# A change to a kernel

A Trainium2 kernel in raw Bass. Each change is traced through the code before it is run; then its result is given, and at the end why.

## The inputs

The reference program's inputs, by name, type and shape:

~~~text
x: float32 [1250, 768]
src: int32 [20000]
dst: int32 [20000]
L0_gnn_W1: float32 [768, 768]
L0_gnn_att_src1: float32 [768]
L0_gnn_att_dst1: float32 [768]
L0_gnn_b1: float32 [768]
L0_gnn_W2: float32 [768, 768]
L0_gnn_att_src2: float32 [768]
L0_gnn_att_dst2: float32 [768]
L0_gnn_b2: float32 [768]
L1_gnn_W1: float32 [768, 2048]
L1_gnn_a1_src: float32 [4, 512]
L1_gnn_a1_dst: float32 [4, 512]
L1_gnn_b1: float32 [2048]
L1_gnn_W2: float32 [2048, 768]
L1_gnn_a2_src: float32 [1, 768]
L1_gnn_a2_dst: float32 [1, 768]
L1_gnn_b2: float32 [768]
~~~

## The kernel

This version passes the check below. Parts that the changes do not touch are left out, as marked.

~~~python
import concourse.bass as bass
from concourse import mybir
from contextlib import ExitStack
N, E, D, HEADS, HID = 1250, 20000, 768, 4, 512
T = 125
NT = N // T
PAIRS = NT // 2
KD = D // 128
# ... lines 9 to 15 stand in the diff
AC = 2 * HEADS
HW0, HW1 = D + 2, HID + 2
NATT = 3 + HEADS
LAST = NATT - 1
def gnn(nc, x, src, dst, W1a, s1a, d1a, b1a, W2a, s2a, d2a, b2a, W1b, s1b, d1b, b1b, W2b, s2b, d2b, b2b, out):
    f32, f32r, bf16, f16 = mybir.dt.float32, mybir.dt.float32r, mybir.dt.bfloat16, mybir.dt.float16
    i32, u16 = mybir.dt.int32, mybir.dt.uint16
    ALU, ACT, AX = mybir.AluOpType, mybir.ActivationFunctionType, mybir.AxisListType
    ctx = ExitStack()
    with ctx:
# ... lines 26 to 35 left out
        mask = sb("mask", [128, 2, N], bf16)
# ... lines 37 to 40 left out
        ring = sb("ring", [128, 2, D], f32)
# ... lines 42 to 45 left out
        arow = sb("arow", [128, N], f32)
        attv = sb("attv", [128, 2, D], f32)
        wb = sb("wb", [128, 2 * KD * (HID + AC) + KH * (D + 2)], f32r)
        stage = sb("stage", [128, 2, D], f32)
        junk = sb("junk", [128, D], f32)
        brow = sb("brow", [128, D], f32)
        ident = sb("ident", [128, 128], f32)
# ... lines 53 to 64 left out
        tab = sb("tab", [1, 3 * NT], i32)
# ... lines 66 to 70 left out
        WA, WB, WC = KD * (D + 2), KD * (HID + AC), KH * (D + 2)
        w0_hi = wb[:, 0:WA].rearrange("p (k f) -> p k f", f=D + 2)
        w0_lo = wb[:, WA:2 * WA].rearrange("p (k f) -> p k f", f=D + 2)
        w1_hi = wb[:, 0:WB].rearrange("p (k f) -> p k f", f=HID + AC)
        w1_lo = wb[:, WB:2 * WB].rearrange("p (k f) -> p k f", f=HID + AC)
        w2_hi = wb[:, 2 * WB:2 * WB + WC].rearrange("p (k f) -> p k f", f=D + 2)
        w2_lo = hb[:, TAIL:TAIL + WC].rearrange("p (k f) -> p k f", f=D + 2)
# ... lines 78 to 99 stand in the diff
        s_oh, s_used, s_self, s_cdone = sem("s_oh"), sem("s_used"), sem("s_self"), sem("s_cdone")
        s_cev, s_mk, s_mst, s_ctr, s_ctev = sem("s_cev"), sem("s_mk"), pair("s_mst"), sem("s_ctr"), sem("s_ctev")
        s_wst, s_att, s_whi, s_wlo, s_wcol, s_wcs, s_hcol = (pair("s_wst"), sem("s_att"), sem("s_whi"), sem("s_wlo"), sem("s_wcol"),
                                                                 sem("s_wcs"), sem("s_hcol"))
        s_nat, s_tr, s_thi, s_tlo, s_tuse = pair("s_nat"), sem("s_tr"), sem("s_thi"), sem("s_tlo"), sem("s_tuse")
# ... lines 105 to 113 left out
        FINAL = (1, LAST)
# ... lines 115 to 122 left out
        def ahead(j): return j > 2 and j != LAST
# ... lines 124 to 131 left out
        def event(key, w, n, k0, c0, width, hi=None, lo=None, att=None, raw=None, ring=True):
# ... lines 133 to 141 left out
        RAW1 = 2 * KD
# ... lines 143 to 161 left out
        def weights_at(chunk, phase, j, i, u, points=(0, 1, 2)):
            at = AT.get((phase, j))
            if isinstance(at, str):
                if 1 in points and u == 1 and not (isinstance(i, int) and i == PAIRS - 1):
                    chunk(at, i, None)
            elif at:
                if not isinstance(i, int):
                    if 1 in points:
                        chunk(at[1], i - 1, u)
                elif at[0 if i == 0 else 2]:
                    for c in [3 * u + point for point in points]:
                        chunk(at[0 if i == 0 else 2], c // 2, c % 2)
# ... lines 174 to 182 left out
        ROUNDS = [(0, 4), (4, 4), (8, 2)]
        NROW = len(ROUNDS)
# ... lines 185 to 188 left out
        def pairs(eng, body, after_first=None, before_last=None):
            body(0)
            if after_first:
                after_first()
            with eng.Fori(1, PAIRS - 1, 1) as i:
                body(i)
            if before_last:
                before_last()
            body(PAIRS - 1)
        def rows(i, u): return bass.ds(i * CP + u * T, T)
        def tile_of(i, u): return bass.ds(2 * i + u, 1)
# ... lines 200 to 207 stand in the diff
                if ev["att"] and isinstance(h, int) and c == 0:
                    vectors(ev)
                g = ev["first"] + c
                if not isinstance(h, int) or not ev["ring"] or (ev["prev"] and not ev["prev"]["ring"]):
                    sp.wait_ge(s_wlo, g)
                elif g >= 2:
                    sp.wait_ge(s_wlo, g - 1)
                rows_ = bass.ds(128 * (ev["k0"] + c), 128)
                sp.dma_start(stage[:, q or 0, 0:w], ev["w"][rows_, ev["c0"]:ev["c0"] + w]).then_inc(s_wst[q or 0], 16)
            def vectors(ev):
                va, vd, g = ev["att"]
                if ev["col_first"]:
                    sp.wait_ge(s_wcol, ev["col_first"])
                for n, v in enumerate((va, vd)):
                    row = v.rearrange("(a f) -> a f", a=1) if g is None else v[g:g + 1, :]
                    w = ev["width"]
                    sp.dma_start(attv[:, n, 0:w], row.broadcast_to([128, w])).then_inc(s_att, 16)
            def bias(j):
                if j:
                    sp.wait_ge(s_oev, og(j - 1) + NT)
                else:
                    sp.wait_ge(s_cdone, NT)
                w = hw(j)
                b = BIAS[j][w * head(j):w * (head(j) + 1)] if head(j) is not None else BIAS[j]
                sp.dma_start(brow[:, 0:w], b.rearrange("(a f) -> a f", a=1).broadcast_to([128, w])).then_inc(s_b, 16)
            def mask_load(j, i, u):
                if not (isinstance(i, int) and j == 0 and i == 0):
                    sp.wait_ge(s_mx, NT * j + 2 * i + u - 1)
                sp.dma_start(mask[0:T, u, :], mask_dram[rows(i, u), :]).then_inc(s_ml[u], 16)
            for c in range(KD):
                chunk("W1a", c // 2, c % 2)
            for t in range(NT):
                sp.wait_ge(s_mk, t + 1)
# ... lines 241 to 246 stand in the diff
                    vectors(EV[at[1]])
            for j in range(NATT):
                def in_h(i):
                    for u in range(2):
                        if ahead(j):
                            mask_load(j, i, u)
                    for u in range(2):
                        weights_at(chunk, "H", j, i, u)
# ... lines 255 to 270 left out
            for u in range(2):
                sp.wait_ge(s_hst[u], 16 * (1 + HEADS) * PAIRS)
                sp.wait_ge(s_xst[u], 16 * 2 * PAIRS)
        @block.gpsimd
        def _(pool):
            g = nc.gpsimd
            g.memset(ident[:, :], 0.0).then_inc(s_iota, 1)
            g.memset(edge[0:NT, 20:30], 1.0).then_inc(s_iota, 1)
            g.memset(ones[:, :], 1.0)
            g.memset(expo[:, :], -0.5)
            g.memset(zeros[:, :], 0.0)
# ... lines 282 to 288 stand in the diff
                            pattern=[[-1, 128]], channel_multiplier=1)
            g.affine_select(out=edge[0:NT, 20:30], in_=edge[0:NT, 20:30], compare_op=ALU.is_gt, fill=0.0, base=0,
                            pattern=[[1, NT]], channel_multiplier=-1).then_inc(s_const, 1)
            def load_tile(srcd, j, i, u):
                t = tb(j) + 2 * i + u
# ... lines 294 to 296 left out
            def h2_load(j, i, u):
                pool.wait_ge(s_hst[u], 16 * (hst(j) + i))
                pool.dma_start(ring[0:T, u, :], h2_dram[rows(i, u), :]).then_inc(s_rl[u], 16)
            def h2_store(j, i, u):
                pool.wait_ge(s_h2ev, h2b(j) + 2 * i + u + 1)
                pool.dma_start(h2_dram[rows(i, u), :], ring[0:T, u, :]).then_inc(s_hst[u], 16)
            for j in range(NATT):
                f = NT * (j == LAST)
                if h_phase(j):
# ... lines 306 to 309 left out
                    more = head(j) is not None and head(j) > 0
# ... lines 311 to 319 left out
                else:
                    for u in range(2):
                        pool.wait_ge(s_hst[u], 16 * (PAIRS if j == 1 else (1 + HEADS) * PAIRS))
                    def split_load(i):
                        for u in range(2):
                            if not (isinstance(i, int) and i == 0):
                                pool.wait_ge(s_split, f + 2 * i + u - 1)
                            pool.dma_start(ring[0:T, u, :], h2_dram[rows(i, u), :]).then_inc(s_rl[u], 16)
                    pairs(pool, split_load)
                    def res_load(i, u):
                        if isinstance(i, int) and i == 0:
                            pool.wait_ge(s_split, f + NT)
                        pool.dma_start(ring[0:T, u, :], (x if j == 1 else x1_dram)[rows(i, u), :]).then_inc(s_rl[u], 16)
# ... lines 333 to 345 left out
        def _(act):
            a = nc.scalar.activation
            def chunk(key, h, q):
# ... lines 349 to 375 left out
            def h_tile(j, i, u):
# ... lines 377 to 380 left out
                if w == D:
                    o = h[0:T, tile_of(i, u), 0:D].rearrange("p a (b f) -> p (a b) f", b=2)
                    a(o, ps_o[0:T, 2 * u:2 * u + 2, 0:HALF], ACT.Copy).then_inc(s_hhi, 1)
                else:
                    o = h[0:T, tile_of(i, u), 0:w].rearrange("p a (b f) -> p (a b) f", b=2)
                    a(o, ps_o[0:T, 2 * u:2 * u + 2, 0:w // 2], ACT.Copy).then_inc(s_hhi, 1)
            def row(j, k):
                rr = NROW * j + k
                t0, n = ROUNDS[k]
                act.wait_ge(s_row, rr + 1)
                a(arow[0:T, T * t0:T * (t0 + n)], ps_h2[0:T, rr % 2, 0:T * n], ACT.Copy).then_inc(s_rev, 1)
            def pair_row(j, i):
                act.wait_ge(s_prow, PAIRS * j + i + 1)
                if not (isinstance(i, int) and i == 0 and j == 0):
                    act.wait_ge(s_arg, NT * (PAIRS * j + i))
                a(prow[0:T, :, :], ps_a[0:T, 0:2 * CP].rearrange("p (a c) -> p a c", a=2), ACT.Copy).then_inc(s_prev, 1)
            def exps(j, i, half):
                for s in range(PAIRS * half, PAIRS * (half + 1)):
                    act.wait_ge(s_arg, NT * (PAIRS * j + i) + s + 1)
                    a(P[0:T, s, :], P[0:T, s, :], ACT.Exp, bias=asc[0:T, 1, s:s + 1]).then_inc(s_exp, 1)
            def p_high(j, i, u):
                p = NT * j + 2 * i + u
                act.wait_ge(s_p, NT * (PAIRS * j + i + 1))
                if not (isinstance(i, int) and i == 0 and j == 0):
                    act.wait_ge(s_agg, p - 1)
                a(p_hi[0:T, u, :, :], P[0:T, :, T * u:T * (u + 1)], ACT.Copy).then_inc(s_phi, 1)
            def evac(j, i, u):
                n = NT * j + 2 * i + u
                if j in FINAL:
                    f = NT * (j == LAST) + 2 * i + u
                    act.wait_ge(s_mean, f + 1)
                    a(junk[0:T, :], nat[0:T, u, :], ACT.Square, bias=col[0:T, u, 3:4], accum_out=col[0:T, u, 4:5])\
                        .then_inc(s_sq, 1)
                elif head(j) is not None:
                    act.wait_ge(s_oev, og(j) + 2 * i + u + 1)
                    a(junk[0:T, 0:HID], nat[0:T, u, 0:HID], ACT.Exp).then_inc(s_eexp, 1)
            def aggregate(j):
# ... lines 418 to 423 left out
                if j == 0:
                    for c in range(KD):
                        chunk("W2a", c // 2, c % 2)
                func = ACT.Relu if j == 0 else ACT.Copy
                def body(i):
                    peeled = isinstance(i, int)
                    more = not (peeled and i == PAIRS - 1)
# ... lines 431 to 436 stand in the diff
                            transposed(tt, before[1], ky(j), func, (0,))
                        if u == 1 and more:
                            exps(j, i + 1, 1)
                        if u == 0 and more:
                            pair_row(j, i + 1)
                        if tt is not None:
                            transposed(tt, before[1], ky(j), func, (1,))
# ... lines 444 to 446 left out
                        if u == 1 and more:
                            p_high(j, i + 1, 0)
                            p_high(j, i + 1, 1)
                pairs(act, body, lambda: free_before_loop("G", j))
                evac(j, PAIRS - 1, 1)
                if j not in FINAL:
                    transposed(tg(j) + NT - 1, 1, ky(j), func)
            def counts_out(t):
                for r, (t0, n) in enumerate(ROUNDS):
# ... lines 456 to 470 stand in the diff
                    if ahead(j):
                        for k in range(3):
                            row(j, k)
                    transposed(tb(j), 0, KD, ACT.Copy)
                    def body(i):
# ... lines 476 to 495 left out
                else:
# ... lines 497 to 502 left out
                    def body(i):
# ... lines 504 to 510 left out
        def _(dve):
            v = nc.vector
            def chunk(key, h, q):
# ... lines 514 to 518 left out
                if ev["att"]:
                    dve.wait_ge(s_att, 32 * (ev["att_first"] + 1))
                    for n in range(2):
# ... lines 522 to 529 left out
                        v.tensor_tensor_reduce(out=junk[:, 0:w], in0=stage[:, u, 0:w], in1=attv[:, n, 0:w], scale=1.0, scalar=0.0,
                                               op0=ALU.mult, op1=ALU.add, accum_out=wct[:, n:n + 1]).then_inc(s_wcol, 1)
                if ev["hi"] is not None:
                    dve.wait_ge(s_whi, ev["hi_first"] + c + 1)
                    ins = v.tensor_tensor(at(ev["lo"], 0, w), stage[:, u, 0:w], at(ev["hi"], 0, w).bitcast(f32), ALU.subtract)
                if ev["att"]:
                    dve.wait_ge(s_wcol, ev["col_first"] + 2 * c + 2)
                    if ev["hi"] is None:
                        to = ev["raw"](c)
                        ins = v.tensor_copy(wc_raw[:, bass.ds(to, 2)], wct[:, :])
                    else:
                        v.tensor_copy(at(ev["hi"], w, w + 2), wct[:, :]).then_inc(s_wcs, 1)
                        dve.wait_ge(s_wcs, ev["own_first"] + c + 1)
                        ins = v.tensor_tensor(at(ev["lo"], w, w + 2), wct[:, :], at(ev["hi"], w, w + 2).bitcast(f32), ALU.subtract)
                ins.then_inc(s_wlo, 1)
            def columns(hi, lo, w, raw, n, last, count):
                dve.wait_ge(s_wlo, done(last))
                r = wc_raw[:, raw:raw + KD * n].rearrange("p (k c) -> p k c", c=n)
                v.tensor_copy(hi[:, :, w:w + n], r).then_inc(s_hcol, 1)
                dve.wait_ge(s_hcol, count + 1)
                v.tensor_tensor(lo[:, :, w:w + n], r, hi[:, :, w:w + n].bitcast(f32), ALU.subtract).then_inc(s_hcol, 1)
# ... lines 551 to 583 left out
            def diag(j, k):
                rr = NROW * j + k
                t0, n = ROUNDS[k]
# ... lines 587 to 597 left out
            def maxes(j, i, u):
                n = NT * j + 2 * i + u
                if isinstance(i, int) and i == 0 and u == 0:
                    dve.wait_ge(s_rev, NROW * (j + 1))
                dve.wait_ge(s_ml[u], 16 * (PAIRS * j + i + 1))
                v.memset(started[0:T, u:u + 1], 0.0)
                v.tensor_tensor_reduce(out=mask[0:T, u, :], in0=arow[0:T, :], in1=mask[0:T, u, :],
                                       scale=1.0, scalar=NEG, op0=ALU.add, op1=ALU.max,
                                       accum_out=mtile[0:T, u:u + 1]).then_inc(s_mx, 1)
                if ahead(j):
                    dve.wait_ge(s_mx, n + 1)
                    v.tensor_copy(M[0:T, tile_of(i, u)], mtile[0:T, u:u + 1]).then_inc(s_mcol, 1)
            def pair_cols(j, i):
                n = 4 * (PAIRS * j + i)
                two = bass.ds(2 * i, 2)
                if ahead(j):
                    dve.wait_ge(s_mcol, NT * (j - 3) + 2 * i + 2)
                    mx = M[0:T, two]
                else:
                    dve.wait_ge(s_mx, NT * j + 2 * i + 2)
                    mx = mtile[0:T, :]
                ad = ad_of(j)[:, two]
                v.tensor_tensor(pc[0:T, 0, :], ad, mx, ALU.add).then_inc(s_pc, 1)
                dve.wait_ge(s_pc, n + 1)
                v.scalar_tensor_tensor(out=pc[0:T, 1, :], in0=pc[0:T, 0, :], scalar=SLOPE, in1=pc[0:T, 0, :], op0=ALU.mult, op1=ALU.max)\
                    .then_inc(s_pc, 1)
                dve.wait_ge(s_pc, n + 2)
                v.tensor_tensor(pc[0:T, 2, :], ad, pc[0:T, 1, :], ALU.subtract).then_inc(s_pc, 1)
                v.scalar_tensor_tensor(out=pc[0:T, 3, :], in0=ad, scalar=SLOPE, in1=pc[0:T, 1, :], op0=ALU.mult, op1=ALU.subtract)\
                    .then_inc(s_pc, 1)
            def pair_diag(j, i):
                n = PAIRS * j + i
                dve.wait_ge(s_pc, 4 * n + 4)
                if isinstance(i, int) and i == 0:
                    dve.wait_ge(s_row, NROW * (j + 1))
                else:
                    dve.wait_ge(s_plo, NT * j + 2 * i)
                v.tensor_tensor(flatP[0:T, 0:2 * CP].rearrange("p (n c) -> p n c", c=T),
                                ident[0:T, 0:T].unsqueeze(1).broadcast_to([T, 4, T]),
                                pc[0:T, 2:4, :].rearrange("p a c -> p (a c)").unsqueeze(2).broadcast_to([T, 4, T]), ALU.mult)\
                    .then_inc(s_pdiag, 1)
            def args(j, i, half):
                if half == 0:
                    if isinstance(i, int) and i == 0:
                        dve.wait_ge(s_as, j + 1)
                    dve.wait_ge(s_prev, PAIRS * j + i + 1)
                for s in range(PAIRS * half, PAIRS * (half + 1)):
                    v.scalar_tensor_tensor(out=P[0:T, s, :], in0=prow[0:T, 0, :], scalar=asc[0:T, 0, s:s + 1],
                                           in1=prow[0:T, 1, :], op0=ALU.add, op1=ALU.max).then_inc(s_arg, 1)
            def counts(j, i, half):
                for s in range(PAIRS * half, PAIRS * (half + 1)):
                    dve.wait_ge(s_exp, NT * (PAIRS * j + i) + s + 1)
                    v.scalar_tensor_tensor(out=P[0:T, s, :], in0=P[0:T, s, :], scalar=1.0,
                                           in1=CT3[0:T, s, bass.ds(i * CP, CP)], op0=ALU.min, op1=ALU.mult).then_inc(s_p, 1)
            def p_low(j, i, u):
                p = NT * j + 2 * i + u
                dve.wait_ge(s_phi, p + 1)
                v.tensor_tensor(p_lo[0:T, u, :, :], P[0:T, :, T * u:T * (u + 1)], p_hi[0:T, u, :, :].bitcast(f32),
                                ALU.subtract).then_inc(s_plo, 1)
            def norm(j, i, u):
# ... lines 658 to 673 left out
                v.scalar_tensor_tensor(out=v3(nat[0:T, u, 0:2 * w]), in0=ps_o[0:T, 2 * u:2 * u + 2, 0:w], scalar=col[0:T, u, 1:2],
                                       in1=v3(brow[0:T, 0:2 * w]), op0=ALU.mult, op1=ALU.add).then_inc(s_oev, 1)
            def stage1(j, i, u):
                norm(j, i, u)
                if j in FINAL:
                    f = NT * (j == LAST) + 2 * i + u
                    dve.wait_ge(s_oev, og(j) + 2 * i + u + 1)
                    dve.wait_ge(s_rl[u], 16 * (rl_final(j) + i + 1))
                    v.scalar_tensor_tensor(out=nat[0:T, u, :], in0=nat[0:T, u, :], scalar=1.0, in1=ring[0:T, u, :],
                                           op0=ALU.mult, op1=ALU.add, accum_out=col[0:T, u, 2:3]).then_inc(s_sum, 1)
                    dve.wait_ge(s_sum, f + 1)
                    v.tensor_scalar(col[0:T, u, 3:4], col[0:T, u, 2:3], -1.0 / D, None, ALU.mult).then_inc(s_mean, 1)
            def stage2(j, i, u):
                if j in FINAL:
                    f = NT * (j == LAST) + 2 * i + u
                    dve.wait_ge(s_sq, f + 1)
                    v.tensor_scalar(col[0:T, u, 5:6], col[0:T, u, 4:5], 1.0 / D, EPS, ALU.mult, ALU.add).then_inc(s_var, 1)
                elif head(j) is not None:
                    e = NT * (j - 2) + 2 * i + u
                    dve.wait_ge(s_eexp, e + 1)
                    v.tensor_scalar(junk[0:T, 0:HID], junk[0:T, 0:HID], 1.0, -1.0, ALU.min, ALU.add).then_inc(s_emin, 1)
                    dve.wait_ge(s_emin, e + 1)
                    v.scalar_tensor_tensor(out=nat[0:T, u, 0:HID], in0=nat[0:T, u, 0:HID], scalar=0.0, in1=junk[0:T, 0:HID],
                                           op0=ALU.max, op1=ALU.add).then_inc(s_y, 1)
# ... lines 698 to 700 left out
            def stage4(j, i, u):
                if j in FINAL:
                    f = NT * (j == LAST) + 2 * i + u
                    dve.wait_ge(s_pow, f + 1)
                    v.tensor_scalar(nat[0:T, u, :], nat[0:T, u, :], col[0:T, u, 3:4], rstd[0:T, u:u + 1], ALU.add, ALU.mult)\
                        .then_inc(s_fin, 1)
                    return
                t = tg(j) + 2 * i + u
                dve.wait_ge(s_tuse, t + 1)
                a_cols(j, "G", i, u)
                if head(j):
                    dve.wait_ge(s_rl[u], 16 * (rl_head(j) + i + 1))
                    r3 = ring[0:T, u, :].rearrange("p (b f) -> p b f", b=2)
                    v.tensor_tensor(r3, r3, ps_h2[0:T, :, 0:HALF], ALU.add).then_inc(s_h2ev, 1)
                else:
                    if not (isinstance(i, int) and i == 0 and j == 0):
                        dve.wait_ge(s_hst[u], 16 * (hst(j) + i))
                    v.tensor_copy(ring[0:T, u, :].rearrange("p (b f) -> p b f", b=2), ps_h2[0:T, :, 0:HALF])\
                        .then_inc(s_h2ev, 1)
            def aggregate(j):
                if not ahead(j):
                    scaled(j)
                    maxes(j, 0, 0)
                    maxes(j, 0, 1)
                    pair_cols(j, 0)
                    pair_diag(j, 0)
                    args(j, 0, 0)
                    args(j, 0, 1)
                    counts(j, 0, 0)
# ... lines 730 to 738 stand in the diff
                    columns(w0_hi, w0_lo, D, 0, 2, "W2a", 0)
                def body(i):
                    peeled = isinstance(i, int)
# ... lines 742 to 747 stand in the diff
                            stage4(j, *before2)
                        if u == 0 and more and not ahead(j):
                            maxes(j, i + 1, 0)
                        if has:
                            stage2(j, *before)
                        if u == 1 and more:
                            args(j, i + 1, 1)
# ... lines 755 to 764 left out
                        if has:
                            stage3(j, *before, (1,))
                        weights_at(chunk, "G", j, i, u, (1,))
                        if u == 0 and more:
                            args(j, i + 1, 0)
                            counts(j, i + 1, 0)
                        if u == 1 and more:
# ... lines 772 to 793 stand in the diff
            v.tensor_tensor(ed(30, 40), ed(30, 40), ed(40, 50), ALU.mult).then_inc(s_prep, 1)
            dve.wait_ge(s_prep, 3)
# ... lines 796 to 808 stand in the diff
            dve.wait_ge(s_prep, 7)
            v.tensor_tensor(ed(16, 17, NT), ed(15, 16, NT), ed(14, 15, NT), ALU.subtract).then_inc(s_prep, 1)
            dve.wait_ge(s_tabps, 1)
            v.tensor_copy(edge[0:1, 20:30], ps_a[0:1, 192:192 + NT])
# ... lines 813 to 819 stand in the diff
            v.memset(h0_hi[0:T, :, D:D + 2].bitcast(f32), 1.0)
            v.memset(h0_lo[0:T, :, D:D + 2].bitcast(f32), 0.0).then_inc(s_ones, 1)
            dve.wait_ge(s_tab, 1)
            def from_counts(t):
# ... lines 824 to 845 stand in the diff
            for j in range(NATT):
                if h_phase(j):
                    if ahead(j):
                        for k in range(3):
                            diag(j, k)
                        scaled(j)
                    if j == 2:
                        dve.wait_ge(s_agg, 2 * NT)
                        v.memset(h1_hi[0:T, :, HID:HID + 2].bitcast(f32), 1.0)
                        v.memset(h1_lo[0:T, :, HID:HID + 2].bitcast(f32), 0.0).then_inc(s_ones, 1)
                    low(tb(j), 0, KD, False)
                    def body(i):
# ... lines 858 to 888 left out
                else:
# ... lines 890 to 896 left out
                    def body(i):
                        for u in range(2):
                            dve.wait_ge(s_hhi, hh(j) + 2 * i + u + 1)
                            h = lambda t: t[0:T, tile_of(i, u), 0:D].rearrange("p a f -> p (a f)")
                            v.tensor_tensor(h(h0_lo), ring[0:T, u, :], h(h0_hi).bitcast(f32), ALU.subtract).then_inc(s_split, 1)
# ... lines 902 to 904 left out
        def _(pe):
            mm = nc.tensor.matmul
            def transposes(t, u, K, ready, r):
                n = K // 2
                if r == 0:
# ... lines 910 to 915 stand in the diff
                ins.then_inc(s_tr, 1)
            def product(o, K, u, w_hi, w_lo, parts, between={}):
                for k in range(K):
                    for a_, b_, st, sp_ in ((tr_hi, w_hi, k == 0, False), (tr_hi, w_lo, False, False), (tr_lo, w_hi, False, k == K - 1)):
                        for b, (c0, c1) in enumerate(parts):
                            ins = mm(o[:, b, 0:c1 - c0], a_[:, u, k, :], b_[:, k, c0:c1], start=st, stop=sp_)
                    if k in between:
                        between[k]()
                    if k == K - 1:
                        ins.then_inc(s_tuse, 1)
            def sum_tile(j, i, u, between):
# ... lines 927 to 931 left out
                for s in range(NT):
                    for a_, b_, st, sp_ in ((p_hi, h_hi, s == 0, False), (p_hi, h_lo, False, False), (p_lo, h_hi, False, s == NT - 1)):
                        for b, (c0, c1) in enumerate(((0, w), (w, 2 * w + 2))):
                            ins = mm(ps_o[0:T, 2 * u + b, 0:c1 - c0], a_[0:T, u, s, :], b_[0:T, s, c0:c1], start=st, stop=sp_)
                    if s == NT - 1:
                        ins.then_inc(s_agg, 1)
                    if s in between:
                        between[s]()
            def row(j, k):
                rr = NROW * j + k
                n = ROUNDS[k][1]
                pe.wait_ge(s_diag, rr + 1)
                if rr >= 2:
                    pe.wait_ge(s_rev, rr - 1)
                if k == 0:
                    if j == 0:
                        pe.wait_ge(s_ctev, 3 * NT)
# ... lines 949 to 952 left out
            def pair_row(j, i):
                n = PAIRS * j + i
                pe.wait_ge(s_pdiag, n + 1)
                if not (isinstance(i, int) and i == 0 and j == 0):
                    pe.wait_ge(s_prev, n)
                mm(ps_a[0:T, 0:2 * CP], ones[0:T, :], flatP[0:T, 0:2 * CP], start=True, stop=True).then_inc(s_prow, 1)
# ... lines 959 to 965 left out
            def next_h(j, i, u):
# ... lines 967 to 970 left out
                    if j == 0:
                        pe.wait_ge(s_hcol, 2)
                    pe.wait_ge(s_rev, NROW * (j + 1))
                n = h2b(j) + 2 * i + u
                if not (isinstance(i, int) and i == 0 and u == 0 and j == 0):
# ... lines 976 to 990 stand in the diff
            mm(ps_a[0:1, 192:202], edge[0:NT, 16:17], edge[0:NT, 20:30], start=True, stop=True).then_inc(s_tabps, 1)
            pe.wait_ge(s_tab, 1)
            BANKS = ((0, 512), (512, 1024), (1024, N))
# ... lines 994 to 1023 stand in the diff
            transpose_counts(NT - 1)
            pe.wait_ge(s_ecol, 1)
            for j in range(NATT):
                if h_phase(j):
                    if ahead(j):
                        for k in range(3):
                            row(j, k)
                    hi, lo = (w0_hi, w0_lo) if j == 0 else (w1_hi, w1_lo)
# ... lines 1032 to 1036 left out
                    def h_tile(i, u):
# ... lines 1038 to 1040 left out
                        if first and u == 0:
                            pe.wait_ge(s_wlo, done({0: "W1a"}.get(j, "W1b%d" % (head(j) or 0))))
                            if j == 0:
                                pe.wait_ge(s_cev, NT)
# ... lines 1045 to 1048 left out
                        between = {}
                        if not (isinstance(i, int) and i == PAIRS - 1 and u == 1):
                            nxt = (i, 1) if u == 0 else (i + 1, 0)
                            between = {0: lambda: transposes(t + 1, 1 - u, KD, nat_ready(*nxt), 0),
# ... lines 1053 to 1058 left out
                    def body(i):
# ... lines 1060 to 1075 left out
                def body(i):
                    peeled = isinstance(i, int)
                    more = not (peeled and i == PAIRS - 1)
                    for u, b in ((0, (i - 1, 1)), (1, (i, 0))):
                        has = j not in FINAL and not (peeled and i == 0 and u == 0)
                        between = {}
                        if has:
                            tt = tg(j) + 2 * b[0] + b[1]
# ... lines 1084 to 1090 stand in the diff
                pairs(pe, body)
                if j not in FINAL:
                    for r in range(2):
                        transposes(tg(j) + NT - 1, 1, ky(j), y_ready(j, PAIRS - 1, 1), r)
                    next_h(j, PAIRS - 1, 1)
_INS = ["x", "src", "dst",
        "L0_gnn_W1", "L0_gnn_att_src1", "L0_gnn_att_dst1", "L0_gnn_b1", "L0_gnn_W2", "L0_gnn_att_src2", "L0_gnn_att_dst2", "L0_gnn_b2",
        "L1_gnn_W1", "L1_gnn_a1_src", "L1_gnn_a1_dst", "L1_gnn_b1", "L1_gnn_W2", "L1_gnn_a2_src", "L1_gnn_a2_dst", "L1_gnn_b2"]
def kernel(**inputs):
# ... lines 1100 to 1104 left out
    arrays, args = {}, []
    for name in _INS:
        a = np.ascontiguousarray(inputs[name])
        arrays["in_" + name] = a
        args.append(nc.dram_tensor("in_" + name, a.shape, mb.dt.from_np(a.dtype), kind="ExternalInput").ap())
    args.append(nc.dram_tensor("out_0", (N, D), mb.dt.float32, kind="ExternalOutput").ap())
# ... lines 1111 to 1113 left out
~~~

## The check

Each version is built for the chip and then run in the instruction-level simulator with its race detector on. The run must end, and the outputs must be finite and agree with the reference within bounds. A version can fail by a data race, a semaphore race, a deadlock, NaN or inf, wrong values, a read of memory that it has not written, or a refusal by the build. The simulator fills memory that was never written with NaN and refuses most reads of bytes that still belong to an earlier tile. The race detector takes semaphore waits and drains, with what follows from them, as order. Queue order serves between TensorE's matmuls and transposes, except in the row-tile case below; on another engine it does not order a compute instruction's write after an earlier compute instruction's read, whatever the distance. It also counts as data races, when nothing orders them, two engines on one PSUM bank and 32-partition quadrant, reads included; two matmuls from different row tiles of one tiling mode into one bank and quadrant; and two Pool instructions in which different Q7 cores both read or both write the same 16 partitions, the cores being counted from each operand's start partition. A wait on an engine's compute instruction covers its earlier compute instructions. Most reads of SBUF or PSUM bytes last written under another tensor's name are refused, padding included.

## Change 1, to the kernel above

~~~diff
--- before.py
+++ after.py
@@ -9,7 +9,9 @@
 KH = HID // 128
 HALF = D // 2
 CP = 2 * T
-NCP = E // CP
+CH = 4
+EC = CH * T
+NS = E // EC
 NEG = -3.0e38
 SLOPE = 0.2
 EPS = 1e-5
@@ -78,22 +80,25 @@
         CT3 = CT[:, :].rearrange("p (s d) -> p s d", d=N)
         flatP = P[:, :, :].rearrange("p s d -> p (s d)")
         iota = flatP[:, 0:625].bitcast(f16)
-        oh_src = [flatP[:, 625:1250].bitcast(f16), flatP[:, 1250:1875].bitcast(f16), brow[:, 0:625].bitcast(f16)]
-        oh_dst = [flatP[:, 1875:1938].bitcast(f16), flatP[:, 1938:2001].bitcast(f16), brow[:, 625:688].bitcast(f16)]
+        flat_stage = stage[:, :, :].rearrange("p u f -> p (u f)")
+        oh_src = [t.bitcast(f16) for t in (flatP[:, 625:1250], flatP[:, 1250:1875], flat_stage[:, 0:625], flat_stage[:, 625:1250],
+                                           brow[:, 0:625])]
+        oh_dst = [flat_stage[:, 1250 + 63 * q:1250 + 63 * (q + 1)].bitcast(f16) for q in range(CH)] + [brow[:, 625:688].bitcast(f16)]
         zeros = flatP[:, 2001:2064].bitcast(f16)
-        ecol = ring[:, 0, 0:4 * NCP].rearrange("p (q c) -> p q c", q=4)
+        ecol = ring[:, 0, 0:2 * CH * NS].rearrange("p (q c) -> p q c", q=2 * CH)
         edge = ring[:, 1, 0:64]
         selfcol = ring[:, 1, 64:64 + NT]
-        C = arow[:, :]
+        C = [arow[:, :], attv[:, :, :].rearrange("p n f -> p (n f)")[:, 0:N]]
         CTw = CT[:, :].bitcast(i32)
         CTf = CT[:, :].bitcast(f32)
-        dst_i, src_i = CTw[0:NCP, 0:CP], CTw[0:NCP, CP:2 * CP]
-        dst_f, src_f = CTf[0:NCP, 2 * CP:3 * CP], CTf[0:NCP, 3 * CP:4 * CP]
+        dst_i, src_i = CTw[0:NS, 0:EC], CTw[0:NS, EC:2 * EC]
+        dst_f, src_f = CTf[0:NS, 2 * EC:3 * EC], CTf[0:NS, 3 * EC:4 * EC]
         ps_o = ctx.enter_context(nc.psum_tensor("ps_o", [128, 4, 512], f32))
         ps_h2 = ctx.enter_context(nc.psum_tensor("ps_h2", [128, 2, 512], f32))
         ps_t = ctx.enter_context(nc.psum_tensor("ps_t", [128, 512], f32))
         ps_a = ctx.enter_context(nc.psum_tensor("ps_a", [128, 512], f32))
         ps_c = ps_o[:, 0:3, :].rearrange("p b f -> p (b f)")
+        ps_ct = [ps_h2[:, 0, :], ps_h2[:, 1, :], ps_t[:, :]]
         s_edges, s_x_const, s_conv, s_const = sem("s_edges"), sem("s_x_const"), sem("s_conv"), sem("s_const")
         s_etr, s_ecol, s_prep, s_tabps, s_tab = sem("s_etr"), sem("s_ecol"), sem("s_prep"), sem("s_tabps"), sem("s_tab")
         s_ltr, s_iota = sem("s_ltr"), sem("s_iota")
@@ -200,8 +205,8 @@
         block = ctx.enter_context(nc.Block())
         @block.sync
         def _(sp):
-            sp.dma_start(dst_i, dst.rearrange("(c e) -> c e", e=CP)).then_inc(s_edges, 16)
-            sp.dma_start(src_i, src.rearrange("(c e) -> c e", e=CP)).then_inc(s_edges, 16)
+            sp.dma_start(dst_i, dst.rearrange("(c e) -> c e", e=EC)).then_inc(s_edges, 16)
+            sp.dma_start(src_i, src.rearrange("(c e) -> c e", e=EC)).then_inc(s_edges, 16)
             def chunk(key, h, q):
                 ev = EV[key]
                 w, c = ev["width"], number(ev, h, q)
@@ -241,6 +246,7 @@
                 sp.dma_start(mask_dram[T * t:T * (t + 1), :], mask[0:T, t % 2, :]).then_inc(s_mst[t % 2], 16)
             for u in range(2):
                 sp.wait_ge(s_mst[u], 16 * PAIRS)
+            sp.wait_ge(s_ctev, 3 * NT)
             def vectors_before_loop(phase, j):
                 at = AT.get((phase, j))
                 if at and not isinstance(at, str) and at[1] and EV[at[1]]["att"]:
@@ -282,7 +288,7 @@
             g.iota(iota[:, :], pattern=[[1, N]], base=0, channel_multiplier=0, allow_small_or_imprecise_dtypes=True)
             g.iota(selfcol[:, :], pattern=[[T, NT]], base=0, channel_multiplier=1, allow_small_or_imprecise_dtypes=True)
             g.iota(edge[:, 0:NT], pattern=[[T, NT]], base=0, channel_multiplier=0, allow_small_or_imprecise_dtypes=True)
-            g.iota(edge[:, 10:11], pattern=[[1, 1]], base=-NCP, channel_multiplier=1, allow_small_or_imprecise_dtypes=True)
+            g.iota(edge[:, 10:11], pattern=[[1, 1]], base=-NS, channel_multiplier=1, allow_small_or_imprecise_dtypes=True)
             g.iota(edge[:, 11:12], pattern=[[1, 1]], base=1, channel_multiplier=1, allow_small_or_imprecise_dtypes=True)
             pool.wait_ge(s_iota, 2)
             g.affine_select(out=ident[:, :], in_=ident[:, :], compare_op=ALU.not_equal, fill=1.0, base=0,
@@ -431,6 +437,18 @@
                     for u, before in ((0, (i - 1, 1)), (1, (i, 0))):
                         has = not (peeled and i == 0 and u == 0)
                         tt = tg(j) + 2 * before[0] + before[1] if j not in FINAL and has else None
+                        if j in FINAL:
+                            if u == 0 and more:
+                                pair_row(j, i + 1)
+                            if has:
+                                evac(j, *before)
+                            if more:
+                                exps(j, i + 1, u)
+                            if u == 1 and more:
+                                p_high(j, i + 1, 0)
+                                p_high(j, i + 1, 1)
+                            weights_at(chunk, "G", j, i, u)
+                            continue
                         if has:
                             evac(j, *before)
                         if tt is not None:
@@ -456,15 +474,16 @@
                     rr = 3 * t + r
                     act.wait_ge(s_ctr, rr + 1)
                     a(CT3[0:T, t0:t0 + n, T * t:T * (t + 1)],
-                      ps_h2[0:T, rr % 2, 0:n * T].rearrange("p (n c) -> p n c", c=T), ACT.Copy).then_inc(s_ctev, 1)
+                      ps_ct[r][0:T, 0:n * T].rearrange("p (n c) -> p n c", c=T), ACT.Copy).then_inc(s_ctev, 1)
             for c in range(KD):
                 chunk("W1a", c // 2, c % 2)
             for t in range(NT):
+                if t >= 2:
+                    act.wait_ge(s_mk, t - 1)
+                act.wait_ge(s_cdone, t + 1)
+                a(C[t % 2][0:T, :], ps_c[0:T, 0:N], ACT.Copy).then_inc(s_cev, 1)
                 if t:
                     counts_out(t - 1)
-                    act.wait_ge(s_mk, t)
-                act.wait_ge(s_cdone, t + 1)
-                a(C[0:T, :], ps_c[0:T, 0:N], ACT.Copy).then_inc(s_cev, 1)
             counts_out(NT - 1)
             for j in range(NATT):
                 if h_phase(j):
@@ -730,9 +749,6 @@
                 counts(j, 0, 1)
                 p_low(j, 0, 0)
                 p_low(j, 0, 1)
-                if ahead(j):
-                    maxes(j, PAIRS - 1, 0)
-                    maxes(j, PAIRS - 1, 1)
                 if j == 0:
                     for c in range(KD):
                         chunk("W2a", c // 2, c % 2)
@@ -742,6 +758,27 @@
                     more = not (peeled and i == PAIRS - 1)
                     for u, before, before2 in ((0, (i - 1, 1), (i - 1, 0)), (1, (i, 0), (i - 1, 1))):
                         has = not (peeled and i == 0 and u == 0)
+                        if j in FINAL:
+                            if u == 0 and more:
+                                maxes(j, i + 1, 0)
+                                maxes(j, i + 1, 1)
+                                pair_cols(j, i + 1)
+                                pair_diag(j, i + 1)
+                            if has:
+                                stage1(j, *before)
+                            if not (peeled and i == 0):
+                                stage4(j, *before2)
+                            if more:
+                                args(j, i + 1, u)
+                            if has:
+                                stage2(j, *before)
+                            if more:
+                                counts(j, i + 1, u)
+                            if u == 1 and more:
+                                p_low(j, i + 1, 0)
+                                p_low(j, i + 1, 1)
+                            weights_at(chunk, "G", j, i, u)
+                            continue
                         if has:
                             stage1(j, *before)
                         if not (peeled and i == 0):
@@ -772,22 +809,23 @@
                             p_low(j, i + 1, 0)
                             p_low(j, i + 1, 1)
                         weights_at(chunk, "G", j, i, u, (2,))
-                pairs(dve, body, None, lambda: columns(w1_hi, w1_lo, HID, RAW1, AC, "W1b0", 2) if j == 1 else None)
+                pairs(dve, body, lambda: [maxes(j, PAIRS - 1, u) for u in range(2)] if ahead(j) else None,
+                      lambda: columns(w1_hi, w1_lo, HID, RAW1, AC, "W1b0", 2) if j == 1 else None)
                 stage1(j, PAIRS - 1, 1)
                 stage4(j, PAIRS - 1, 0)
                 stage2(j, PAIRS - 1, 1)
                 stage3(j, PAIRS - 1, 1)
                 stage4(j, PAIRS - 1, 1)
-            dve.sem_inc(s_oh, 2 * NCP)
+            dve.sem_inc(s_oh, CH * NS)
             dve.wait_ge(s_edges, 32)
             v.tensor_copy(dst_f, dst_i)
             v.tensor_copy(src_f, src_i).then_inc(s_conv, 1)
             dve.wait_ge(s_conv, 1)
-            v.tensor_reduce(out=edge[0:NCP, 12:13], in_=dst_f, axis=AX.X, op=ALU.min)
-            v.tensor_reduce(out=edge[0:NCP, 13:14], in_=dst_f, axis=AX.X, op=ALU.max).then_inc(s_prep, 1)
+            v.tensor_reduce(out=edge[0:NS, 12:13], in_=dst_f, axis=AX.X, op=ALU.min)
+            v.tensor_reduce(out=edge[0:NS, 13:14], in_=dst_f, axis=AX.X, op=ALU.max).then_inc(s_prep, 1)
             dve.wait_ge(s_prep, 1)
             dve.wait_ge(s_const, 1)
-            ed = lambda a, b, p=NCP: edge[0:p, a:b]
+            ed = lambda a, b, p=NS: edge[0:p, a:b]
             v.tensor_scalar(ed(30, 40), ed(0, NT), ed(13, 14), None, ALU.is_le)
             v.tensor_scalar(ed(40, 50), ed(0, NT), float(T - 1), ed(12, 13), ALU.add, ALU.is_ge).then_inc(s_prep, 1)
             dve.wait_ge(s_prep, 2)
@@ -796,13 +834,13 @@
             v.tensor_scalar(ed(40, 50), ed(30, 40), ed(10, 11), None, ALU.mult)
             v.tensor_scalar(ed(50, 60), ed(30, 40), ed(11, 12), None, ALU.mult).then_inc(s_prep, 1)
             dve.wait_ge(s_etr, 1)
-            v.tensor_copy(ecol[0:T], ps_t[0:T, 0:4 * NCP].rearrange("p (q c) -> p q c", q=4)).then_inc(s_ecol, 1)
+            v.tensor_copy(ecol[0:T], ps_t[0:T, 0:2 * CH * NS].rearrange("p (q c) -> p q c", q=2 * CH)).then_inc(s_ecol, 1)
             dve.wait_ge(s_ltr, 1)
             ps_lim = ps_a
-            v.tensor_reduce(out=ed(14, 15, NT), in_=ps_lim[0:NT, 0:NCP], axis=AX.X, op=ALU.min)
-            v.tensor_reduce(out=ed(15, 16, NT), in_=ps_lim[0:NT, NCP:2 * NCP], axis=AX.X, op=ALU.max).then_inc(s_prep, 1)
+            v.tensor_reduce(out=ed(14, 15, NT), in_=ps_lim[0:NT, 0:NS], axis=AX.X, op=ALU.min)
+            v.tensor_reduce(out=ed(15, 16, NT), in_=ps_lim[0:NT, NS:2 * NS], axis=AX.X, op=ALU.max).then_inc(s_prep, 1)
             dve.wait_ge(s_prep, 5)
-            v.tensor_scalar(ed(14, 15, NT), ed(14, 15, NT), float(NCP), float(NCP - 1), ALU.add, ALU.min).then_inc(s_prep, 1)
+            v.tensor_scalar(ed(14, 15, NT), ed(14, 15, NT), float(NS), float(NS - 1), ALU.add, ALU.min).then_inc(s_prep, 1)
             dve.wait_ge(s_prep, 6)
             v.scalar_tensor_tensor(out=ed(15, 16, NT), in0=ed(14, 15, NT), scalar=1.0, in1=ed(15, 16, NT), op0=ALU.add, op1=ALU.max)\
                 .then_inc(s_prep, 1)
@@ -813,7 +851,7 @@
             v.tensor_copy(edge[0:1, 30:50], ps_a[0:1, 160:180]).then_inc(s_prep, 1)
             dve.wait_ge(s_prep, 9)
             v.tensor_copy(tab[0:1, 0:2 * NT], edge[0:1, 30:50])
-            v.scalar_tensor_tensor(out=tab[0:1, 2 * NT:3 * NT], in0=edge[0:1, 20:30], scalar=float(NCP), in1=edge[0:1, 30:40],
+            v.scalar_tensor_tensor(out=tab[0:1, 2 * NT:3 * NT], in0=edge[0:1, 20:30], scalar=float(NS), in1=edge[0:1, 30:40],
                                    op0=ALU.add, op1=ALU.subtract).then_inc(s_tab, 1)
             for c in range(KD):
                 chunk("W1a", c // 2, c % 2)
@@ -824,22 +862,22 @@
                 dve.wait_ge(s_cev, t + 1)
                 if t >= 2:
                     dve.wait_ge(s_mst[t % 2], 16 * (t // 2))
-                v.tensor_scalar(mask[0:T, t % 2, :], C[0:T, :], 0.5, NEG, ALU.is_lt, ALU.mult).then_inc(s_mk, 1)
+                v.tensor_scalar(mask[0:T, t % 2, :], C[t % 2][0:T, :], 0.5, NEG, ALU.is_lt, ALU.mult).then_inc(s_mk, 1)
             dve.wait_ge(s_ecol, 1)
             for t in range(NT):
-                lo = dve.value_load(tab[0:1, t:t + 1], min_val=0, max_val=NCP - 1)
-                hi = dve.value_load(tab[0:1, NT + t:NT + t + 1], min_val=1, max_val=NCP)
-                sh = dve.value_load(tab[0:1, 2 * NT + t:2 * NT + t + 1], min_val=1, max_val=NCP * NT)
+                lo = dve.value_load(tab[0:1, t:t + 1], min_val=0, max_val=NS - 1)
+                hi = dve.value_load(tab[0:1, NT + t:NT + t + 1], min_val=1, max_val=NS)
+                sh = dve.value_load(tab[0:1, 2 * NT + t:2 * NT + t + 1], min_val=1, max_val=NS * NT)
                 with dve.Fori(lo, hi, 1) as c:
-                    for q in range(2):
-                        dve.wait_ge(s_used, 2 * (c + sh) + q + 1)
+                    for q in range(CH):
+                        dve.wait_ge(s_used, CH * (c + sh) + q + 1)
                         v.tensor_scalar(oh_dst[q][0:T, 0:T], iota[0:T, T * t:T * (t + 1)], ecol[0:T, q, bass.ds(c, 1)], None, ALU.is_equal)
-                        v.tensor_scalar(oh_src[q][0:T, :], iota[0:T, :], ecol[0:T, 2 + q, bass.ds(c, 1)], None, ALU.is_equal)\
+                        v.tensor_scalar(oh_src[q][0:T, :], iota[0:T, :], ecol[0:T, CH + q, bass.ds(c, 1)], None, ALU.is_equal)\
                             .then_inc(s_oh, 1)
                 if t:
                     dve.wait_ge(s_cdone, t)
-                v.tensor_scalar(oh_dst[2][0:T, 0:T], iota[0:T, T * t:T * (t + 1)], selfcol[0:T, t:t + 1], None, ALU.is_equal)
-                v.tensor_scalar(oh_src[2][0:T, :], iota[0:T, :], selfcol[0:T, t:t + 1], None, ALU.is_equal).then_inc(s_self, 1)
+                v.tensor_scalar(oh_dst[CH][0:T, 0:T], iota[0:T, T * t:T * (t + 1)], selfcol[0:T, t:t + 1], None, ALU.is_equal)
+                v.tensor_scalar(oh_src[CH][0:T, :], iota[0:T, :], selfcol[0:T, t:t + 1], None, ALU.is_equal).then_inc(s_self, 1)
                 if t:
                     from_counts(t - 1)
             from_counts(NT - 1)
@@ -910,6 +948,8 @@
                     ready()
                 if not (isinstance(t, int) and t == 0 and r == 0):
                     pe.wait_ge(s_tlo, 2 * t + r)
+                else:
+                    pe.wait_ge(s_ctev, 3 * NT)
                 for k in range(n):
                     kk = n * r + k
                     ins = nc.tensor.transpose(ps_t[:, T * k:T * (k + 1)], nat[0:T, u, 128 * kk:128 * (kk + 1)], ident[0:T, 0:T])
@@ -976,15 +1016,16 @@
                     pe.wait_ge(s_h2ev, n)
                 hi, lo = (w0_hi, w0_lo) if j == 0 else (w2_hi, w2_lo)
                 product(ps_h2[0:T], ky(j), u, hi, lo, ((0, HALF), (HALF, D + 2)))
-            pe.sem_inc(s_used, 2 * NCP + 2)
+            pe.sem_inc(s_used, CH * NS + CH)
             pe.wait_ge(s_const, 1)
             pe.wait_ge(s_conv, 1)
-            for q, t in enumerate((dst_f, dst_f, src_f, src_f)):
-                ins = nc.tensor.transpose(ps_t[0:T, NCP * q:NCP * (q + 1)], t[:, T * (q % 2):T * (q % 2 + 1)], ident[0:NCP, 0:NCP])
+            for q in range(2 * CH):
+                ins = nc.tensor.transpose(ps_t[0:T, NS * q:NS * (q + 1)], (dst_f, src_f)[q // CH][:, T * (q % CH):T * (q % CH + 1)],
+                                          ident[0:NS, 0:NS])
             ins.then_inc(s_etr, 1)
             pe.wait_ge(s_prep, 4)
-            nc.tensor.transpose(ps_a[0:NT, 0:NCP], edge[0:NCP, 40:50], ident[0:NCP, 0:NCP])
-            nc.tensor.transpose(ps_a[0:NT, NCP:2 * NCP], edge[0:NCP, 50:60], ident[0:NCP, 0:NCP]).then_inc(s_ltr, 1)
+            nc.tensor.transpose(ps_a[0:NT, 0:NS], edge[0:NS, 40:50], ident[0:NS, 0:NS])
+            nc.tensor.transpose(ps_a[0:NT, NS:2 * NS], edge[0:NS, 50:60], ident[0:NS, 0:NS]).then_inc(s_ltr, 1)
             pe.wait_ge(s_prep, 8)
             mm(ps_a[0:1, 160:170], edge[0:NT, 14:15], ident[0:NT, 0:NT], start=True, stop=True)
             mm(ps_a[0:1, 170:180], edge[0:NT, 15:16], ident[0:NT, 0:NT], start=True, stop=True)
@@ -994,30 +1035,29 @@
             def transpose_counts(t):
                 pe.wait_ge(s_cev, t + 1)
                 for r, (t0, n) in enumerate(ROUNDS):
-                    rr = 3 * t + r
-                    if rr >= 2:
-                        pe.wait_ge(s_ctev, rr - 1)
+                    if t:
+                        pe.wait_ge(s_ctev, 3 * t + r - 2)
                     for q in range(n):
-                        ins = nc.tensor.transpose(ps_h2[0:T, rr % 2, T * q:T * (q + 1)], C[0:T, T * (t0 + q):T * (t0 + q + 1)],
+                        ins = nc.tensor.transpose(ps_ct[r][0:T, T * q:T * (q + 1)], C[t % 2][0:T, T * (t0 + q):T * (t0 + q + 1)],
                                                   ident[0:T, 0:T])
                     ins.then_inc(s_ctr, 1)
             for t in range(NT):
-                lo = pe.value_load(tab[0:1, t:t + 1], min_val=0, max_val=NCP - 1)
-                hi = pe.value_load(tab[0:1, NT + t:NT + t + 1], min_val=1, max_val=NCP)
-                sh = pe.value_load(tab[0:1, 2 * NT + t:2 * NT + t + 1], min_val=1, max_val=NCP * NT)
+                lo = pe.value_load(tab[0:1, t:t + 1], min_val=0, max_val=NS - 1)
+                hi = pe.value_load(tab[0:1, NT + t:NT + t + 1], min_val=1, max_val=NS)
+                sh = pe.value_load(tab[0:1, 2 * NT + t:2 * NT + t + 1], min_val=1, max_val=NS * NT)
                 if t:
                     pe.wait_ge(s_cev, t)
                 for b, (c0, c1) in enumerate(BANKS):
                     mm(ps_o[0:T, b, 0:c1 - c0], zeros[0:T, 0:T], iota[0:T, c0:c1], start=True, stop=False)
                 with pe.Fori(lo, hi, 1) as c:
-                    for q in range(2):
-                        pe.wait_ge(s_oh, 2 * (c + sh) + q + 1)
+                    for q in range(CH):
+                        pe.wait_ge(s_oh, CH * (c + sh) + q + 1)
                         for b, (c0, c1) in enumerate(BANKS):
                             ins = mm(ps_o[0:T, b, 0:c1 - c0], oh_dst[q][0:T, 0:T], oh_src[q][0:T, c0:c1], start=False, stop=False)
                         ins.then_inc(s_used, 1)
                 pe.wait_ge(s_self, t + 1)
                 for b, (c0, c1) in enumerate(BANKS):
-                    ins = mm(ps_o[0:T, b, 0:c1 - c0], oh_dst[2][0:T, 0:T], oh_src[2][0:T, c0:c1], start=False, stop=True)
+                    ins = mm(ps_o[0:T, b, 0:c1 - c0], oh_dst[CH][0:T, 0:T], oh_src[CH][0:T, c0:c1], start=False, stop=True)
                 ins.then_inc(s_cdone, 1)
                 if t:
                     transpose_counts(t - 1)
@@ -1084,7 +1124,7 @@
                             between[4] = lambda: transposes(tt, b[1], ky(j), y_ready(j, *b), 0)
                             between[8] = lambda: transposes(tt, b[1], ky(j), None, 1)
                         if u == 0 and more:
-                            between[6] = lambda: pair_row(j, i + 1)
+                            between[5 if j in FINAL else 6] = lambda: pair_row(j, i + 1)
                         sum_tile(j, i, u, between)
                         if has:
                             next_h(j, *b)
~~~

### Trace

1. The hunks, in diff order.
- Constants: `CH = 4`, `EC = 500`, `NS = 40` replace `NCP = 80`.
- Views: one-hot slots 2, 3 and all four `oh_dst` move into `stage`. `ecol` is regrouped, `C` becomes `arow` and `attv`, `dst_i`..`src_f` change shape, and `ps_ct` names `ps_h2` banks 0 and 1 and `ps_t`.
- SP: edge loads by `EC`, and `sp.wait_ge(s_ctev, 3 * NT)`.
- Pool: iota base `-NS`.
- ACT: a FINAL branch, `ps_ct` in `counts_out`, and the evacuation of tile t ahead of `counts_out(t - 1)`.
- DVE: the ahead `maxes(PAIRS-1)` go to after body(0), a FINAL branch, and table arithmetic in `NS`.
- DVE one-hot loops by `CH`.
- PE: a wait in `transposes`, eight edge transposes, new waits in `transpose_counts`, loops by `CH`, and `pair_row` at step 5 for FINAL.

2. Shapes. E/EC = 20000/500 = 40 rows. `ecol` takes 2*4*40 = 320 columns of a 768-wide ring slot, and `ps_t[..., NS * q]` ends at 320 of 512. In `stage`, the sources take 0:625 and 625:1250, and the destinations take 1250 + 63*4 = 1502 of 1536. A 63-word slot gives 126 halves for T = 125. The four edge areas end at 2000 words of `CT`; `CT3` needs NT*N 16-bit elements, so 6250 words. `attv` flattened has 1536 words for N = 1250. All fit.

3. Edge indexing. For q = 0..3 the transpose takes `dst_f[:, T*q:...]`, for q = 4..7 `src_f`. DVE reads `ecol[.., q, ..]` and `ecol[.., CH + q, ..]`. These agree. A [40,125] input with `ident[0:NS, 0:NS]` gives [125,40]. In the limits the iota is p-40, then `+ float(NS)` with min 39, so the first chunk is right. `ps_a` is used to column 80, below the 160 of the table.

4. Do the semaphore values of the one-hot ring match? The table word is prefix + 40 - lo, so c + sh = 40 + m for running trip m. PE waits `s_oh` >= 160 + 4m + q + 1, and DVE preloads `CH * NS` = 160. For m = 0, q = 0 it is 161, the first one-hot. DVE waits `s_used` >= 160 + 4m + q + 1 against a preload of 164: m = 0 passes at once, while m = 1, q = 0 needs 165, which is PE's first use of slot 0. For m = 5, q = 3 it needs 184 = 164 + 20, the use of m = 4, q = 3. The largest sh is 360 + 40 = 400 = `NS * NT`, inside the load bound.

5. Is `stage` free when DVE first writes a one-hot in it? Its users are the `W1a` loads, ACT's high parts and DVE's own reads. DVE queue order does not cover a write after an earlier read. In the last chunk the subtraction reading `stage` precedes `v.tensor_copy(at(ev["hi"], w, w + 2)...).then_inc(s_wcs, 1)`, and `dve.wait_ge(s_wcs, ...)` follows. The reductions are covered by the `s_wcol` wait. ACT is covered by `dve.wait_ge(s_whi, ...)`. The load wait itself is in left-out lines 522 to 529, but the chunk reads the same data there. No write slips ahead.

6. Who writes `stage` or `attv` next? SP, after `sp.wait_ge(s_ctev, 3 * NT)`. The value 30 is ACT's copy of round 2 of tile 9, behind PE transposes issued after all count matmuls. PE matmuls complete in program order, so every one-hot read and every transpose read of `C` is over. DVE's last read of `C[1]` is `s_mk` 10, which SP awaited in its store loop. Nothing in the counting needs an SP action behind this wait, so no cycle arises either.

7. Double `C`. Before ACT writes `C[0]` again at t = 2 it waits `s_mk` >= 1 (the mask of tile 0) and `s_cdone` >= 3. PE runs `transpose_counts(0)` in trip 1, before the third `s_cdone`. At t = 9 it is `s_mk` >= 8 (tile 7) and `s_cdone` 10, with `transpose_counts(7)` in trip 8. The first write of `attv` at t = 1 waits `s_cdone` 2, behind DVE's `s_self` and so behind its `W1a` reads of `attv`.

8. PSUM rounds. PE waits `s_ctev` >= 3t + r - 2: t = 1, r = 0 gives 1, the copy of (0,0); t = 9, r = 2 gives 27, the copy of (8,2). Each round now has its own bank, and with these waits and ACT's `s_ctr` waits ACT and PE are ordered on each of them within the counting. At t = 0 there is no wait, yet `ps_t` was read by DVE into `ecol`. DVE passes `dve.wait_ge(s_ecol, 1)` before the one-hots, and PE waits `s_self` 1. That is ordered. Later, the first `transposes` on `ps_t` takes the `else` with `s_ctev` 30, and `row(0, 0)` has the same wait for `ps_h2`.

9. Can the reordered counting loop deadlock? ACT t: `s_mk` t-1 needs DVE's `from_counts(t - 2)` in trip t-1, which needs `s_cev` t-1, already given. PE trip t: `transpose_counts(t - 1)` needs `s_cev` t and copies of t-2, done in ACT trip t-1. ACT then copies t-1 while PE goes on. DVE's `s_cdone` t wait needs no later DVE work. Every edge points backward.

10. FINAL branch (j = 1, 6, neither `ahead`). DVE u = 0: maxes, cols, diag for i+1. `pair_diag` waits `s_plo` NT*j + 2(i+1), all of pair i, so P may be overwritten. PE emits `pair_row` at s = 5 of `sum_tile(i, 0)`, whose buffers depend on stage1(i-1,0), earlier. ACT `pair_row` first, then `evac` on `s_mean` from stage1, then `exps`. DVE issues `args` before `stage2`'s wait on `s_sq`, and ACT has `evac` before `exps`. At u = 1 `p_high` waits the ten `s_p` and `s_agg` of tile (i,u), which PE reaches without it. No cycle for i = 0, 2 or 4; at 4 `more` is false on all three engines, and the tail handles (4,1).

11. `junk` is shared: ACT's Square writes it and DVE's weight chunk writes it where `ev["att"]` is set. The DVE chunk follows `stage2`'s `s_sq` wait, and the next `evac` waits an `s_mean` issued after the chunk. Ordered. `stage3` is not called in the branch; its body is in left-out lines 698 to 700. Nothing printed in FINAL waits on it: `stage4` there needs `s_pow`, which follows `s_var`.

12. Chunk order. `weights_at` with default points gives the same chunks in the same order. `W1b0` is chunks 0..5 over i = 1..3, before `columns`. SP's G order (lines 255 to 270) is left out. Mask (i+1,1) must arrive before the chunk of u = 0; the printed `args(j, i + 1, 0)` needs both maxima in the same half, so no contradiction is visible.

13. Moved `maxes(PAIRS-1)`. For ahead j, `pair_cols` of body(0) reads `M` columns 2, 3 and needs `s_mcol` 4. Columns 8, 9 are first read in body(3), waiting for 10, with the maxima issued after body(0). `mtile` is not read meanwhile, mask slots stay held by `s_mx`, and `arow` is rewritten only after the next `diag`. Whether SP needs the late `s_mx` before body(0)'s weights lies in left-out lines.

14. Weighing. No printed line shows a fault. The riskiest new access is the one-hots in `stage` against the next weight loads, closed by `sp.wait_ge(s_ctev, 3 * NT)`. The remaining risk is a deadlock through SP's unseen order. The forecast is a pass.

Verdict before the run: it passes the check (chance of passing: 84 in 100).

### Result

The version passed the check.

## Why change 1 passed

A near version failed with a data race:

~~~text
PsumBankConflict: PSUM bank conflict (core 0): Activation READ(ps_t) and the earlier PE WRITE(ps_t) both use PSUM bank 6, partitions 0-31, and nothing orders them: the earlier instruction is PE instruction #764 and engine Activation is only synchronized with PE instructions through #761.
Prior Instruction I-10056 :  PE Matmult out=[dt.float32@ps_t_set+250:[[512, 128], [1, 125]]] in=[dt.float32@ident_set:[[128, 125], [1, 125]], dt.float32@nat_set+256:[[1536, 125], [1, 128]]] start_tensor_calc=True stop_tensor_calc=True is_transpose=True tile_size=(128, 128) tile_position=(0, 0)  update:S[s_tr]++1
[cut]
~~~

From that version to this one:

~~~diff
--- before.py
+++ after.py
@@ -949,4 +949,6 @@
                 if not (isinstance(t, int) and t == 0 and r == 0):
                     pe.wait_ge(s_tlo, 2 * t + r)
+                else:
+                    pe.wait_ge(s_ctev, 3 * NT)
                 for k in range(n):
                     kk = n * r + k
~~~

The round-2 counts now go through `ps_t`: `ps_ct = [ps_h2[:, 0, :], ps_h2[:, 1, :], ps_t[:, :]]`. The next use of that bank is the first half of nat's transposes, where `t == 0 and r == 0` skips the `s_tlo` wait. The added `else` makes PE wait `pe.wait_ge(s_ctev, 3 * NT)`, value 30, ACT's copy of tile 9, round 2. The `s_ctev` wait in `row` does not help: `ahead(0)` is false, so no `row` precedes these transposes at j = 0.

The near version lacks the `else`. Its message names a PE transpose at `ps_t_set+250` from `nat_set+256`, incrementing `s_tr`. That is k = 2 (T*2 = 250, 128*2 = 256), the last of the r = 0 group, #764. An Activation read of `ps_t` was synchronized only through #761. The read is likely the round-2 copy of tile 9 in `counts_out`; the printed message does not show it. Before the change counts used `ps_h2` only, so `ps_t` had no such reader.

The deciding rule is in the check and the message: two engines on one PSUM bank and quadrant need an order. The Trainium skill's PSUM page says the same for the chip, as a hardware error. Chip behaviour was not run.

The trace in hindsight. The forecast was right. Step 8 decided it: the first `transposes` on `ps_t` "takes the `else` with `s_ctev` 30", exactly the line that the near version lacks. Step 14 ranked the one-hots in `stage` as riskiest, while the near run showed the `ps_t` handover; step 8 had closed it. The pass settles, for the simulator, the deadlock doubt about SP's order, which rested on left-out lines in steps 12 and 13, and the unseen load wait of step 5 and `stage3` body of step 11.

To carry over. When a PSUM bank gains a new reader in an earlier phase, find the next phase's first write to that bank, especially where a first-trip condition skips its usual wait, and check that it waits for the last new read.
